# A change to a kernel

A Trainium2 kernel in raw Bass. Each change is traced through the code before it is run; then its result is given, and at the end why.

## The inputs

From the reference program:

~~~python
kernel_name = 'mk_seq_postln_d1_jaxref_r8_99b0c4'
~~~

The reference program's inputs, by name, type and shape:

~~~text
L0_attn_input_embeds: bfloat16 [8, 256, 128]
L0_attn_Wq: bfloat16 [1024, 128]
L0_attn_bq: bfloat16 [1024]
L0_attn_Wk: bfloat16 [1024, 128]
L0_attn_bk: bfloat16 [1024]
L0_attn_Wv: bfloat16 [1024, 128]
L0_attn_bv: bfloat16 [1024]
L0_attn_Wo: bfloat16 [128, 1024]
L0_attn_bo: bfloat16 [128]
L0_ffn_gate_w: float32 [128, 8]
L0_ffn_w1: float32 [8, 128, 64]
L0_ffn_b1: float32 [8, 64]
L0_ffn_w2: float32 [8, 64, 128]
L0_ffn_b2: float32 [8, 128]
~~~

## The kernel

This version passes the check below. Parts that the changes do not touch are left out, as marked.

~~~python
from contextlib import ExitStack
import concourse.bass as bass
import numpy as np
from concourse import mybir
ALU = mybir.AluOpType
ACT = mybir.ActivationFunctionType
BF16 = mybir.dt.bfloat16
F32 = mybir.dt.float32
U32 = mybir.dt.uint32
AX_X = mybir.AxisListType.X
P = 128
S = 256
HID = 128
NH = 16
DH = 64
NB = 8
TOK = NB * S
UH = 8
UNITS = NB * NH // UH
QT = S // P
EXPERTS = 8
EH = 64
NE = EXPERTS * EH // P
TC = 512
TT = TC // P
TILES = TOK // P
ROPE_BASE = 10000.0
EPS = 1e-5
EARLY = 3
M_ROW = 64
ROPE_DMAS = 8
TWO_ONES = 0x3F803F80
def columns(parts):
    at, first = {}, 0
    for name, width in parts:
# ... lines 36 to 47 stand in the diff
        def sem(name):
# ... lines 49 to 60 stand in the diff
        bo_sb = part_b("bo")[0:1, :]
        cos_sb = part_b("cos")
        sin_sb = part_b("sin")
        id_sb = part_b("ident")
        xT_sb = in_b[:, PACK_B["xT0"][0]:PACK_B["xT1"][1]]
# ... lines 66 to 93 stand in the diff
        mhalf = sb("mhalf", [P, TT], F32)
        x1 = sb("x1", [P, TILES, HID], BF16)
        x1T = sb("x1T", [HID, TOK], BF16)
# ... lines 97 to 107 left out
        exp_of = sb("exp_of", [24, NE, P], BF16)
# ... lines 109 to 137 left out
        ps_s = [bank(f"ps_s{i}") for i in range(2)]
        ps_t = [bank(f"ps_t{i}") for i in range(2)]
# ... lines 140 to 145 stand in the diff
        half_ready = sem("half_ready")
# ... lines 147 to 156 stand in the diff
        sin_ready = sem("sin_ready")
        cos_ready = sem("cos_ready")
        rope_ready = sem("rope_ready")
        qk_in = [sem(f"qk_in{i}") for i in range(4)]
        m_in = [sem(f"m_in{i}") for i in range(2)]
        v_proj = sem("v_proj")
        v_ready = sem("v_ready")
        s_ready = sem("s_ready")
        max_done = sem("max_done")
        mT_psum = sem("mT_psum")
        mT_ready = sem("mT_ready")
# ... lines 168 to 172 left out
        oT_psum = sem("oT_psum")
# ... lines 174 to 180 stand in the diff
        g_step = sem("g_step")
# ... lines 182 to 189 left out
        z_step = sem("z_step")
# ... lines 191 to 197 stand in the diff
        ROUTED = [(0, TILES - TT), (TILES - TT, TT)]
        PIECES = [(TT * tc, TT) for tc in range(TOK // TC - 1)] + [(TILES - TT, TT // 2), (TILES - TT // 2, TT // 2)]
        PIECE_BANKS = [ps_o[0], ps_o[1], ps_o[0], ps_o[1], ps_m[1]]
        LAST = NB - 1
        Z_STEPS = 4
        def maxima_at(T, i):
            u, h = (T + 1, EARLY + i) if i < UH - EARLY else (T + 2, i - (UH - EARLY))
            return [(u, h)] if 0 <= u < UNITS else []
        block = ctx.enter_context(nc.Block())
        def need(eng, s, value):
            if isinstance(value, int) and value <= 0:
# ... lines 209 to 220 stand in the diff
        def has(T):
            return dict(attend=0 <= T < UNITS, maxima=0 <= T + 1 < UNITS, value=0 <= T + 2 < UNITS,
# ... lines 223 to 254 stand in the diff
                sp.dma_start(out[:, first:first + count, :], y_sb[:, p % 2, 0:count]).then_inc(stored[p % 2], 16)
            for i in range(2):
                sp.wait_ge(stored[i], 16 * len(PIECES[i::2]))
        @block.tensor
        def _(pe):
            read_out = [None, None]
            def take(i, reader, value):
                if read_out[i] is not None:
                    pe.wait_ge(*read_out[i])
# ... lines 264 to 294 stand in the diff
                    need(pe, m_in[u % 2], it * 32 + 16 * (u // 2 + 1))
# ... lines 296 to 303 stand in the diff
                if h == 0:
                    pe.wait_ge(v_ready, n(it, 2, 2 * (u // 2), 4))
                if h % 2 == 0:
                    need(pe, norm_done, n(it, 4, u, h // 2 - 1))
# ... lines 308 to 315 left out
                mm.then_inc(pv_done, 1)
            def turn_o(b, t, it):
                take(t, oT_ready, it * 4 + 2 * b + t + 1)
                pe.wait_ge(norm_done, n(it, 4, 2 * b, 8))
                for c in range(8):
                    mm = nc.tensor.transpose(ps_m[t][:, 64 * c:64 * c + 64].bitcast(BF16),
                                             o_sb[:, b % 2, t, 2 * c:2 * c + 2, :].rearrange("p h d -> p (h d)"),
# ... lines 323 to 343 stand in the diff
                pe.wait_ge(ln_step, LN_STEPS * ((first + count) // QT))
                for t in range(count):
                    mm = nc.tensor.transpose(ps_m[X1_BANK[i]][:, 64 * t:64 * t + 64].bitcast(BF16),
                                             x1[:, first + t, :], id_sb[:])
                mm.then_inc(x1T_psum, 1)
# ... lines 349 to 386 left out
            def experts_out(tc, t):
# ... lines 388 to 398 left out
                for c in range(NE):
                    mm = nc.tensor.matmul(y, hs[:, tc % 2, c, t * P:t * P + P], w2_sb[:, c, :],
                                          start=False, stop=(c == NE - 1))
                if TT * tc + t + 1 in [first + count for first, count in PIECES]:
                    mm.then_inc(y_ready, 1)
            def slot(T, it):
                s = has(T)
                b = (T - 2) // 2
# ... lines 407 to 420 stand in the diff
                if T >= 1:
                    times_v(T - 1, 6, it)
# ... lines 423 to 429 stand in the diff
                    times_v(T - 1, 7, it)
                find_scores(2)
                if T == 15:
# ... lines 433 to 439 stand in the diff
                find_scores(3)
                if s["attend"]:
# ... lines 442 to 450 left out
                if T == 15:
# ... lines 452 to 473 stand in the diff
                    times_v(T, 3, it)
                find_scores(6)
                if s["close"]:
# ... lines 477 to 500 stand in the diff
            pe.wait_ge(split_step, 15)
            for k in range(NE * TOK // TC):
# ... lines 503 to 517 left out
            for t in range(TT):
# ... lines 519 to 524 stand in the diff
            def read_proj(u, g, a, it):
                act.wait_ge(proj_ready, n(it, 4, u, 2 * g + a + 1))
                if g == 0 and a == 0:
# ... lines 528 to 534 stand in the diff
                act.wait_ge(v_proj, n(it, 2, u, c + 1))
                nc.scalar.copy(v_sb[:, (u // 2) % 2, u % 2, UH * c:UH * c + UH, 0:DH],
                               ps_m[c][:].rearrange("p (h d) -> p h d", d=DH)).then_inc(v_ready, 1)
            def read_oT(b, t, it):
                act.wait_ge(oT_psum, it * 4 + 2 * b + t + 1)
                nc.scalar.copy(oT_sb[:, t].rearrange("p c s -> p (c s)"), ps_m[t][:].bitcast(BF16)).then_inc(oT_ready, 1)
            def exp(u, h, it):
                act.wait_ge(t_ready, n(it, UH, u, h + 1))
                need(act, pv_done, n(it, UH, u, h - 3))
                nc.scalar.activation(probs[:, h % 4].rearrange("p c s -> p (c s)"), ps_t[h % 2][:], ACT.Exp,
                                     scale=DH ** -0.5).then_inc(exp_done, 1)
            def gate_exp(r):
# ... lines 547 to 563 stand in the diff
                if s["attend"]:
                    exp(T, 2, it)
                if s["attend"]:
                    exp(T, 3, it)
                if s["close"]:
                    read_oT((T - 2) // 2, 0, it)
# ... lines 570 to 589 stand in the diff
                act.wait_ge(h_ready, k + 1)
                need(act, hs_ready, k - 2)
                nc.scalar.activation(hg[:, k % 3, :], ps_s[k % 2][:], ACT.Gelu,
                                     bias=b1_sb[:, k % NE:k % NE + 1]).then_inc(gelu_done, 1)
# ... lines 594 to 598 left out
        def _(pool):
# ... lines 600 to 604 left out
            def split(whole, rest, parts):
                step(nc.gpsimd.tensor_copy(parts(0), whole))
                step(nc.gpsimd.tensor_tensor(rest, whole, parts(0), ALU.subtract))
# ... lines 608 to 632 stand in the diff
        @block.vector
        def _(dve):
# ... lines 635 to 671 stand in the diff
                w = 16 * ((u - 2) // 2 + 1)
                need(dve, m_in[u % 2], it * 32 + w)
                nc.vector.tensor_copy(mT_sb[:, u % 2, :], ps_m[1][0:UH * QT, 0:P // 2].bitcast(BF16)).then_inc(mT_ready, 1)
            def invert_sums(u, pair, it):
                dve.wait_ge(pv_done, n(it, UH, u, 2 * pair + 2))
                o = ps_o[pair % 2][:, 0:4 * (DH + 1)].rearrange("p (k d) -> p k d", d=DH + 1)
                nc.vector.reciprocal(r_sum[:, pair % 2, :], o[:, :, DH]).then_inc(sum_inv, 1)
            def normalise(u, pair, it):
# ... lines 680 to 682 left out
                head = UH * (u % 2) + 2 * pair
                nc.vector.tensor_tensor(
                    o_sb[:, b % 2, :, head:head + 2, :].rearrange("p t h d -> p h t d"),
# ... lines 686 to 744 stand in the diff
                nc.vector.tensor_copy(x1T[:, first * P:(first + count) * P],
                                      ps_m[X1_BANK[i]][:, 0:64 * count].bitcast(BF16)).then_inc(x1T_ready, 1)
            def route(r, k):
                first, count = ROUTED[r]
# ... lines 749 to 797 left out
                last.then_inc(g_step, 1)
            def read_weights(i):
                bank, first, count = ((0, 0, 8), (1, 8, 4), (0, 12, 4))[i]
                dve.wait_ge(wtT_psum, i + 1)
                nc.vector.tensor_copy(wtT[:, first * P:(first + count) * P],
                                      ps_m[bank][0:24, 0:64 * count].bitcast(BF16)).then_inc(wtT_ready, 1)
            def slot(T, it):
                s = has(T)
                b = (T - 2) // 2
# ... lines 807 to 814 stand in the diff
# ... lines 815 to 839 left out
# ... lines 840 to 852 stand in the diff
# ... lines 853 to 856 left out
                if s["attend"]:
# ... lines 858 to 869 stand in the diff
                    route(0, 6)
                if s["maxima"]:
# ... lines 872 to 920 stand in the diff
                dve.wait_ge(w_ready, k + 1)
                dve.wait_ge(gelu_done, k + 1)
                need(dve, y_ready, tc - 1)
                nc.vector.tensor_tensor(hs[:, tc % 2, c, :], hg[:, k % 3, :], ps_t[k % 2][:],
                                        ALU.mult).then_inc(hs_ready, 1)
            def residual(p):
# ... lines 927 to 929 left out
                nc.vector.tensor_tensor(z[:, p % 2, 0:count], y, x1[:, first:first + count, :], ALU.add).then_inc(z_step, 1)
            def moments(p):
# ... lines 932 to 939 left out
                last.then_inc(z_step, 1)
                dve.wait_ge(z_step, Z_STEPS * p + 3)
                nc.vector.tensor_scalar(ve2[:, 0:count], mv2[:, 0:count, 1], EPS, None, ALU.add).then_inc(z_step, 1)
            def normed(p):
                dve.wait_ge(rs2_ready, p + 1)
                need(dve, stored[p % 2], 16 * (p // 2))
                for t in range(PIECES[p][1]):
                    last = nc.vector.tensor_scalar(y_sb[:, p % 2, t, :], z[:, p % 2, t, :], mv2[:, t, 0:1],
                                                   rs2[:, t:t + 1], ALU.subtract, ALU.mult)
# ... lines 949 to 956 stand in the diff
                    route(1, step)
# ... lines 958 to 979 left out
def kernel(L0_attn_input_embeds, L0_attn_Wq, L0_attn_bq, L0_attn_Wk, L0_attn_bk, L0_attn_Wv, L0_attn_bv,
# ... lines 981 to 993 left out
    expert_of = np.zeros((24, NE, P), bf16)
# ... lines 995 to 997 left out
    wq, wk = by_half(L0_attn_Wq), by_half(L0_attn_Wk)
    bo = np.zeros((P, HID), bf16)
    bo[0] = np.asarray(L0_attn_bo)
    b2 = np.zeros((P, HID), np.float32)
    for i in range(3):
# ... lines 1003 to 1013 stand in the diff
        "bo": bo,
        "cos": np.cos(angle).astype(bf16),
        "sin": np.sin(angle).astype(bf16),
        "ident": np.eye(P, dtype=bf16),
    }
    parts_f = {
        "gate_w": np.asarray(L0_ffn_gate_w),
        "w1": np.asarray(L0_ffn_w1).transpose(1, 0, 2),
        "b1": np.asarray(L0_ffn_b1).reshape(NE, P).T,
        "w2": np.asarray(L0_ffn_w2).reshape(NE, P, HID).transpose(1, 0, 2),
        "b2": b2,
# ... lines 1025 to 1031 stand in the diff
    }
# ... lines 1033 to 1040 left out
~~~

## The check

Each version is built for the chip and then run in the instruction-level simulator with its race detector on. The run must end, and the outputs must be finite and agree with the reference within bounds. A version can fail by a data race, a semaphore race, a deadlock, NaN or inf, wrong values, a read of memory that it has not written, or a refusal by the build. The simulator fills memory that was never written with NaN and refuses most reads of bytes that still belong to an earlier tile.

## Change 1, to the kernel above

~~~diff
--- before.py
+++ after.py
@@ -36,12 +36,12 @@
         at[name] = (first, first + width)
         first += width
     return at, first
-PACK_B, COLS_B = columns([("wqk1", 2 * 4 * P), ("wv", NH * DH), ("wqk0", 2 * 4 * P), ("bqk", 16), ("cos", S),
-                          ("sin", S), ("xT0", TC), ("xT1", TOK - TC), ("wo", 8 * HID), ("bv", 8), ("bo", HID),
-                          ("ident", P)])
+PACK_B, COLS_B = columns([("wv", NH * DH), ("wqk1", 2 * 4 * P), ("wqk01", 4 * P), ("cos", S), ("sin", S),
+                          ("wqk00", 4 * P), ("bqk", 16), ("xT0", S), ("xT1", TOK - S), ("wo", 8 * HID), ("bv", 8),
+                          ("bo", HID), ("ident", P)])
 PACK_F, COLS_F = columns([("w1", EXPERTS * EH), ("gate_w", EXPERTS), ("b1", NE), ("w2", NE * HID), ("b2", HID),
                           ("expert_id", EXPERTS)])
-def postln_block(nc, x, packed_b, packed_f, expert_of, out):
+def postln_block(nc, packed_b, packed_f, expert_of, out):
     with ExitStack() as ctx:
         def sb(name, shape, dt):
             return ctx.enter_context(nc.sbuf_tensor(name, shape, dt))
@@ -49,12 +49,13 @@
             return ctx.enter_context(nc.semaphore(name))
         in_b = sb("in_b", [P, COLS_B], BF16)
         in_f = sb("in_f", [P, COLS_F], F32)
-        x_sb = sb("x_sb", [P, TILES, HID], BF16)
         def part_b(name):
             return in_b[:, PACK_B[name][0]:PACK_B[name][1]]
         def part_f(name):
             return in_f[:, PACK_F[name][0]:PACK_F[name][1]]
-        wqk = [part_b(f"wqk{i}").rearrange("p (a c m) -> p a c m", a=2, m=P) for i in range(2)]
+        wqk = [[part_b("wqk00"), part_b("wqk01")],
+               [part_b("wqk1")[:, 0:4 * P], part_b("wqk1")[:, 4 * P:8 * P]]]
+        wqk = [[w.rearrange("p (a c m) -> p a c m", a=2, m=P) for w in of_unit] for of_unit in wqk]
         wv_sb = part_b("wv")
         wo_sb = part_b("wo").rearrange("p (c d) -> p c d", d=HID)
         bv_sb = part_b("bv")
@@ -66,28 +67,25 @@
         bqk = sb("bqk", [P, 2, 8], F32)
         bv_rep = sb("bv_rep", [P, 8, P], BF16)
         ones_row = sb("ones_row", [1, P], BF16)
-        v_bias = sb("v_bias", [P, HID], F32)
-        o_bias = sb("o_bias", [P, HID], BF16)
+        bias = sb("bias", [P, HID], F32)
+        bias_r = sb("bias_r", [P, HID], F32)
+        bias_p = sb("bias_p", [P, HID], BF16)
+        row_share = sb("row_share", [P, P], BF16)
         raw = sb("raw", [P, 2, 2, 2, 2, S], BF16)
         by_cos = sb("by_cos", [P, 2, 2, 2, S], BF16)
         by_sin = sb("by_sin", [P, 2, 2, 2, S], BF16)
         roped = sb("roped", [P, 2, 2, 2, 2, S], BF16)
-        qk = sb("qk", [P, 4, 2, UH, S], BF16)
+        qk = sb("qk", [P, 4, 2, 4, 2, S], BF16)
         v_sb = sb("v_sb", [P, 2, 2, NH, DH + 1], BF16)
-        row_max = sb("row_max", [P, 2, UH, QT], BF16)
+        row_max = sb("row_max", [P, 2, 4, 2, QT], BF16)
         mT_sb = sb("mT_sb", [UH * QT, 2, P], BF16)
         probs = sb("probs", [P, 4, QT, S], BF16)
         r_sum = sb("r_sum", [P, 2, 4], F32)
         o_sb = sb("o_sb", [P, 2, QT, NH, DH], BF16)
         oT_sb = sb("oT_sb", [P, QT, 8, P], BF16)
-        attn = sb("attn", [P, QT, HID], BF16)
-        attn_b = sb("attn_b", [P, QT, HID], BF16)
-        res = sb("res", [P, QT, HID], BF16)
         st1 = sb("st1", [P, QT, 6], F32)
         mv1 = sb("mv1", [P, QT, 2], F32)
-        mv1b = sb("mv1b", [P, QT, 2], BF16)
-        ve1 = sb("ve1", [P, QT], BF16)
-        sd1 = sb("sd1", [P, QT], BF16)
+        ve1 = sb("ve1", [P, QT], F32)
         rs1 = sb("rs1", [P, QT], F32)
         half_b = sb("half_b", [P, QT], BF16)
         warm_up = sb("warm_up", [P, QT], BF16)
@@ -140,6 +138,7 @@
         ps_o = [bank(f"ps_o{i}") for i in range(2)]
         ps_m = [bank(f"ps_m{i}") for i in range(2)]
         in_first = sem("in_first")
+        in_table = sem("in_table")
         in_second = sem("in_second")
         in_rest = sem("in_rest")
         in_late = sem("in_late")
@@ -147,10 +146,10 @@
         consts_ready = sem("consts_ready")
         bv_ready = sem("bv_ready")
         bias_ready = sem("bias_ready")
-        out_bias_ready = sem("out_bias_ready")
+        bias_read = sem("bias_read")
+        bias_step = sem("bias_step")
         pad_ready = sem("pad_ready")
-        pad_zero = sem("pad_zero")
-        pool_zero = sem("pool_zero")
+        pool_pad = sem("pool_pad")
         split_step = sem("split_step")
         proj_ready = sem("proj_ready")
         raw_ready = sem("raw_ready")
@@ -174,7 +173,7 @@
         oT_ready = sem("oT_ready")
         wo_done = sem("wo_done")
         ln_step = sem("ln_step")
-        sd_ready = sem("sd_ready")
+        rs1_ready = sem("rs1_ready")
         x1T_psum = sem("x1T_psum")
         x1T_ready = sem("x1T_ready")
         logits_ready = sem("logits_ready")
@@ -191,7 +190,7 @@
         rs2_ready = sem("rs2_ready")
         y_out = sem("y_out")
         stored = [sem(f"stored{i}") for i in range(2)]
-        LN_STEPS = 10
+        LN_STEPS = 4
         G_STEPS = 16
         X1_TURNS = [(0, 8), (8, 4), (12, 4)]
         X1_BANK = (1, 0, 1)
@@ -209,12 +208,7 @@
                 return
             eng.wait_ge(s, value)
         def run(eng, slot):
-            for T in range(-3, 1):
-                slot(T, 0)
-            with eng.Fori(0, 3) as it:
-                for T in range(1, 5):
-                    slot(T, it)
-            for T in range(13, 17):
+            for T in range(UNITS + 1):
                 slot(T, 0)
         def n(it, per_unit, units, more=0):
             return it * (4 * per_unit) + (per_unit * units + more)
@@ -223,32 +217,35 @@
                         project=0 <= T + 3 < UNITS, close=T in range(2, UNITS, 2))
         @block.sync
         def _(sp):
-            first, end = PACK_B["wqk0"][0], PACK_B["xT0"][1]
+            first, end = PACK_B["wqk00"][0], PACK_B["xT0"][1]
+            second = PACK_B["wqk01"][0]
             sp.dma_start(in_b[:, first:end], packed_b[:, first:end]).then_inc(in_first, 16)
-            sp.dma_start(in_b[:, 0:first], packed_b[:, 0:first]).then_inc(in_second, 16)
+            sp.dma_start(in_b[:, 0:second], packed_b[:, 0:second]).then_inc(in_second, 16)
             sp.dma_start(in_b[:, end:COLS_B], packed_b[:, end:COLS_B]).then_inc(in_rest, 16)
-            sp.dma_start(x_sb[:], x).then_inc(in_rest, 16)
+            def maxima_row(u):
+                sp.wait_ge(mT_ready, u + 1)
+                if u == 0:
+                    sp.wait_ge(pad_ready, 4)
+                    sp.wait_ge(pool_pad, 4)
+                sp.dma_start(qk[M_ROW:M_ROW + 1, u % 4, 0], mT_sb[:, u % 2, :]).then_inc(m_in[u % 2], 16)
+            def regroup(u):
+                sp.wait_ge(rope_ready, 2 * u + 2)
+                for g in range(4):
+                    for half in range(2):
+                        sp.dma_start(qk[32 * half:32 * half + 32, u % 4, :, g],
+                                     roped[32 * g:32 * g + 32, u % 2, half]).then_inc(qk_in[u % 4], 16)
             def slot(T, it):
                 s = has(T)
                 if s["maxima"]:
-                    u = T + 1
-                    need(sp, mT_ready, n(it, 1, u, 1))
-                    if T == -1:
-                        sp.wait_ge(pad_ready, 4)
-                    dst = qk[M_ROW:M_ROW + 1, u % 4, 0, :, :]
-                    sp.dma_start(dst, mT_sb[:, u % 2, :]).then_inc(m_in[u % 2], 16)
+                    maxima_row(T + 1)
                 if s["project"]:
-                    u = T + 3
-                    need(sp, rope_ready, n(it, 2, u, 2))
-                    for g in range(4):
-                        for half in range(2):
-                            from_g = roped[32 * g:32 * g + 32, u % 2, half].rearrange("p a j s -> p (a j) s")
-                            to = qk[32 * half:32 * half + 32, u % 4, :, :, :].rearrange(
-                                "p a (j g) s -> p (a j) g s", g=4)[:, :, g, :]
-                            sp.dma_start(to, from_g).then_inc(qk_in[u % 4], 16)
-                if T == -3:
-                    sp.dma_start(in_f[:], packed_f).then_inc(in_late, 16)
-                    sp.dma_start(exp_of[:], expert_of).then_inc(in_late, 16)
+                    regroup(T + 3)
+            regroup(0)
+            maxima_row(0)
+            regroup(1)
+            regroup(2)
+            sp.dma_start(in_f[:], packed_f).then_inc(in_late, 16)
+            sp.dma_start(exp_of[:], expert_of).then_inc(in_late, 16)
             run(sp, slot)
             for p, (first, count) in enumerate(PIECES):
                 sp.wait_ge(y_out, p + 1)
@@ -264,31 +261,45 @@
                 read_out[i] = (reader, value)
             pe.wait_ge(in_first, 16)
             def project(u, g, a, it):
-                take(a, raw_ready, n(it, 4, u, 2 * g + a + 1))
-                tok = it * (2 * S) + (u // 2) * S
+                take(1 - a, raw_ready, n(it, 4, u, 2 * g + a + 1))
+                if u == 0 and g == 1:
+                    pe.wait_ge(in_table, 16)
+                tok = (u // 2) * S
                 for half in range(2):
-                    mm = nc.tensor.matmul(ps_m[a][:, half * S:half * S + S], wqk[u % 2][:, a, 2 * g + half, :],
-                                          xT_sb[:, bass.ds(tok, S)], start=True, stop=True)
+                    mm = nc.tensor.matmul(ps_m[1 - a][:, half * S:half * S + S], wqk[u % 2][g][:, a, half, :],
+                                          xT_sb[:, tok:tok + S], start=True, stop=True)
                 mm.then_inc(proj_ready, 1)
             def value(u, c, it):
                 take(c, v_ready, n(it, 2, u, c + 1))
-                tok = it * (2 * S) + (u // 2) * S + (u % 2) * P
-                nc.tensor.matmul(ps_m[c][:], xT_sb[:, bass.ds(tok, P)], wv_sb[:, c * 512:c * 512 + 512],
+                tok = (u // 2) * S + (u % 2) * P
+                nc.tensor.matmul(ps_m[c][:], xT_sb[:, tok:tok + P], wv_sb[:, c * 512:c * 512 + 512],
                                  start=True, stop=True).then_inc(v_proj, 1)
             def maxima(u, h, it):
+                if u < 2:
+                    pe.wait_ge(rope_ready, 1 + h // 4 if u == 0 else 4)
+                    need(pe, max_done, n(0, UH, u, h - 1))
+                    rows = roped[32 * (h % 4):32 * (h % 4) + 32]
+                    for t in range(QT):
+                        for half in range(2):
+                            mm = nc.tensor.matmul(ps_s[h % 2][:, t * S:t * S + S],
+                                                  rows[:, u, half, 0, h // 4, t * P:t * P + P],
+                                                  rows[:, u, half, 1, h // 4, :],
+                                                  start=(half == 0), stop=(half == 1))
+                    mm.then_inc(s_ready, 1)
+                    return
                 if h == 0:
                     need(pe, qk_in[u % 4], it * (16 * ROPE_DMAS) + 16 * ROPE_DMAS * (u // 4 + 1))
                 need(pe, max_done, n(it, UH, u, h - 1))
                 for t in range(QT):
                     mm = nc.tensor.matmul(ps_s[h % 2][:, t * S:t * S + S],
-                                          qk[0:DH, u % 4, 0, h, t * P:t * P + P],
-                                          qk[0:DH, u % 4, 1, h, :], start=True, stop=True)
+                                          qk[0:DH, u % 4, 0, h % 4, h // 4, t * P:t * P + P],
+                                          qk[0:DH, u % 4, 1, h % 4, h // 4, :], start=True, stop=True)
                 mm.then_inc(s_ready, 1)
             def turn_maxima(u, it):
                 take(1, mT_ready, n(it, 1, u, 1))
                 pe.wait_ge(max_done, n(it, UH, u, UH))
                 nc.tensor.transpose(ps_m[1][0:UH * QT, 0:P // 2].bitcast(BF16),
-                                    row_max[:, u % 2].rearrange("p h t -> p (h t)"),
+                                    row_max[:, u % 2].rearrange("p g j t -> p (g j t)"),
                                     id_sb[:]).then_inc(mT_psum, 1)
             def scores(u, h, it):
                 if h == 0:
@@ -296,8 +307,8 @@
                 need(pe, exp_done, n(it, UH, u, h - 1))
                 for c in range(QT):
                     mm = nc.tensor.matmul(ps_t[h % 2][:, c * S:c * S + S],
-                                          qk[:, u % 4, 1, h, c * P:c * P + P],
-                                          qk[:, u % 4, 0, h, :], start=True, stop=True)
+                                          qk[:, u % 4, 1, h % 4, h // 4, c * P:c * P + P],
+                                          qk[:, u % 4, 0, h % 4, h // 4, :], start=True, stop=True)
                 mm.then_inc(t_ready, 1)
             def times_v(u, h, it):
                 pe.wait_ge(exp_done, n(it, UH, u, h + 1))
@@ -323,21 +334,26 @@
                                              id_sb[:])
                 mm.then_inc(oT_psum, 1)
             def out_proj(b, it):
-                take(0, ln_step, it * (2 * LN_STEPS) + LN_STEPS * b + 1)
-                pe.wait_ge(oT_ready, it * 4 + 2 * b + 2)
+                take(0, ln_step, LN_STEPS * b + 4)
+                pe.wait_ge(oT_ready, 2 * b + 2)
+                if b == 0:
+                    pe.wait_ge(bias_step, 5)
                 for t in range(QT):
+                    y = ps_m[0][:, t * HID:t * HID + HID]
+                    tok = b * S + t * P
+                    nc.tensor.matmul(y, row_share[:], bias_p[:], start=True, stop=False)
+                    nc.tensor.matmul(y, xT_sb[:, tok:tok + P], id_sb[:], start=False, stop=False)
                     for c in range(8):
-                        mm = nc.tensor.matmul(ps_m[0][:, t * HID:t * HID + HID], oT_sb[:, t, c, :],
-                                              wo_sb[:, c, :], start=(c == 0), stop=(c == 7))
+                        mm = nc.tensor.matmul(y, oT_sb[:, t, c, :], wo_sb[:, c, :], start=False, stop=(c == 7))
                 mm.then_inc(wo_done, 1)
             def biases():
                 pe.wait_ge(bv_ready, 1)
-                take(0, out_bias_ready, 1)
+                take(0, bias_read, 1)
+                nc.tensor.matmul(ps_m[0][:, 0:HID], ones_row[:], bo_sb[:], start=True, stop=False)
                 for c in range(8):
-                    nc.tensor.matmul(ps_m[0][:, 0:HID], bv_rep[:, c, :], wo_sb[:, c, :],
-                                     start=(c == 0), stop=(c == 7))
-                nc.tensor.matmul(ps_m[0][:, HID:2 * HID], ones_row[:], bo_sb[:],
-                                 start=True, stop=True).then_inc(bias_ready, 1)
+                    mm = nc.tensor.matmul(ps_m[0][:, 0:HID], bv_rep[:, c, :], wo_sb[:, c, :],
+                                          start=False, stop=(c == 7))
+                mm.then_inc(bias_ready, 1)
             def turn_x1(i):
                 first, count = X1_TURNS[i]
                 take(X1_BANK[i], x1T_ready, i + 1)
@@ -407,14 +423,12 @@
                 def find_scores(i):
                     for u, h in maxima_at(T, i):
                         maxima(u, h, it)
-                if T == -2:
-                    pe.wait_ge(in_second, 16)
                 find_scores(0)
                 if s["attend"]:
                     scores(T, 0, it)
                 if T == 13:
                     turn_x1(0)
-                if s["project"] and T != -1:
+                if s["project"]:
                     project(T + 3, 0, 0, it)
                 if T == 14:
                     logits(0)
@@ -423,7 +437,7 @@
                 find_scores(1)
                 if s["attend"]:
                     scores(T, 1, it)
-                if s["project"] and T != -1:
+                if s["project"]:
                     project(T + 3, 0, 1, it)
                     project(T + 3, 1, 0, it)
                 if T >= 1:
@@ -433,7 +447,7 @@
                     hidden(0)
                 if s["attend"]:
                     scores(T, 2, it)
-                if s["project"] and T != -1:
+                if s["project"]:
                     project(T + 3, 1, 1, it)
                 if s["attend"]:
                     times_v(T, 0, it)
@@ -452,22 +466,18 @@
                     turn_weights(0)
                 if s["attend"]:
                     scores(T, 4, it)
-                if T == -2:
-                    project(2, 0, 0, it)
-                    project(2, 0, 1, it)
-                    project(2, 1, 0, it)
-                    project(2, 1, 1, it)
                 if T == 15:
                     turn_weights(1)
                 if s["attend"]:
                     times_v(T, 2, it)
+                if s["value"]:
+                    value(T + 2, 0, it)
+                    value(T + 2, 1, it)
                 find_scores(5)
                 if s["attend"]:
                     scores(T, 5, it)
                 if s["maxima"]:
                     turn_maxima(T + 1, it)
-                if T == -2:
-                    biases()
                 if T == 15:
                     hidden(1)
                 if s["attend"]:
@@ -477,24 +487,28 @@
                     out_proj(b, it)
                 if s["attend"]:
                     scores(T, 6, it)
-                if s["value"]:
-                    value(T + 2, 0, it)
-                    value(T + 2, 1, it)
+                if T == 0:
+                    biases()
                 if s["attend"]:
                     times_v(T, 4, it)
                 find_scores(7)
                 if s["attend"]:
                     scores(T, 7, it)
                     times_v(T, 5, it)
-            for T in range(-3, 1):
-                slot(T, 0)
-            with pe.Fori(0, 3) as it:
-                read_out[:] = [(v_ready, n(it, 2, 2, 1)), (v_ready, n(it, 2, 2, 2))]
-                for T in range(1, 5):
-                    slot(T, it)
-            read_out[:] = [(v_ready, 2 * 14 + 1), (v_ready, 2 * 14 + 2)]
-            for T in range(13, 17):
-                slot(T, 0)
+            for i in range(4):
+                project(0, i // 2, i % 2, 0)
+            pe.wait_ge(in_second, 16)
+            for h in range(UH):
+                if h == 4:
+                    pe.wait_ge(in_rest, 16)
+                project(1 + h // 4, h // 2 % 2, h % 2, 0)
+                maxima(0, h, 0)
+            turn_maxima(0, 0)
+            for c in range(4):
+                value(c // 2, c % 2, 0)
+            for h in range(EARLY):
+                maxima(1, h, 0)
+            run(pe, slot)
             turn_o(LAST, 0, 0)
             turn_o(LAST, 1, 0)
             pe.wait_ge(wtT_ready, 2)
@@ -519,6 +533,8 @@
                 experts_out(TOK // TC - 1, t)
         @block.scalar
         def _(act):
+            first, end = PACK_B["wqk01"][0], PACK_B["sin"][1]
+            act.dma_start(in_b[:, first:end], packed_b[:, first:end]).then_inc(in_table, 16)
             act.wait_ge(half_ready, 1)
             nc.scalar.copy(warm_up[:], half_b[:])
             act.wait_ge(consts_ready, 1)
@@ -528,7 +544,7 @@
                     need(act, rope_ready, n(it, 2, u - 2, 2))
                 for half in range(2):
                     chunk = 4 * (u % 2) + 2 * g + half
-                    last = nc.scalar.activation(raw[:, u % 2, g, a, half, :], ps_m[a][:, half * S:half * S + S],
+                    last = nc.scalar.activation(raw[:, u % 2, g, a, half, :], ps_m[1 - a][:, half * S:half * S + S],
                                                 ACT.Identity, bias=bqk[:, a, chunk:chunk + 1])
                 last.then_inc(raw_ready, 1)
             def read_value(u, c, it):
@@ -547,17 +563,23 @@
                 act.wait_ge(g_step, G_STEPS * r + 2)
                 first, count = ROUTED[r]
                 nc.scalar.activation(g_e[:, first:first + count], g_sh[:, first:first + count], ACT.Exp).then_inc(g_exp, 1)
+            def repeat_bv():
+                act.wait_ge(in_rest, 16)
+                nc.scalar.copy(bv_rep[:], bv_sb[:].unsqueeze(2).broadcast_to([P, 8, P])).then_inc(bv_ready, 1)
+            def read_bias():
+                act.wait_ge(bias_ready, 1)
+                nc.scalar.copy(bias[:], ps_m[0][:, 0:HID]).then_inc(bias_read, 1)
             def slot(T, it):
                 s = has(T)
                 if s["attend"]:
                     exp(T, 0, it)
                 if T == 14:
                     gate_exp(0)
-                if s["project"] and T != -1:
+                if s["project"]:
                     read_proj(T + 3, 0, 0, it)
                 if s["attend"]:
                     exp(T, 1, it)
-                if s["project"] and T != -1:
+                if s["project"]:
                     read_proj(T + 3, 0, 1, it)
                     read_proj(T + 3, 1, 0, it)
                     read_proj(T + 3, 1, 1, it)
@@ -570,20 +592,23 @@
                     read_oT((T - 2) // 2, 1, it)
                 if s["attend"]:
                     exp(T, 4, it)
-                if T == -2:
-                    read_proj(2, 0, 0, it)
-                    read_proj(2, 0, 1, it)
-                    read_proj(2, 1, 0, it)
-                    read_proj(2, 1, 1, it)
-                if s["attend"]:
-                    exp(T, 5, it)
                 if s["value"]:
                     read_value(T + 2, 0, it)
                     read_value(T + 2, 1, it)
                 if s["attend"]:
+                    exp(T, 5, it)
+                if s["attend"]:
                     exp(T, 6, it)
+                if T == 0:
+                    read_bias()
                 if s["attend"]:
                     exp(T, 7, it)
+            for u in range(3):
+                for i in range(4):
+                    read_proj(u, i // 2, i % 2, 0)
+            repeat_bv()
+            for c in range(4):
+                read_value(c // 2, c % 2, 0)
             run(act, slot)
             act.wait_ge(in_late, 2 * 16)
             for k in range(NE * TOK // TC):
@@ -608,25 +633,37 @@
                 step(nc.gpsimd.tensor_copy(parts(1), rest))
                 step(nc.gpsimd.tensor_tensor(rest, rest, parts(1), ALU.subtract))
                 step(nc.gpsimd.tensor_copy(parts(2), rest))
-            def deviation(b, it):
-                pool.wait_ge(ln_step, it * (2 * LN_STEPS) + LN_STEPS * b + 7)
-                nc.gpsimd.tensor_tensor(sd1[:], ve1[:], half_b[:], ALU.pow).then_inc(sd_ready, 1)
+            def inverse_deviation(b):
+                pool.wait_ge(ln_step, LN_STEPS * b + 3)
+                nc.gpsimd.tensor_tensor(rs1[:], ve1[:], mhalf[:, 0:QT], ALU.pow).then_inc(rs1_ready, 1)
+            def split_bias():
+                pool.wait_ge(bias_read, 1)
+                nc.gpsimd.tensor_copy(bias_p[:], bias[:]).then_inc(bias_step, 1)
+                pool.wait_ge(bias_step, 1)
+                nc.gpsimd.tensor_tensor(bias_r[64:P], bias[64:P], bias_p[64:P], ALU.subtract).then_inc(bias_step, 1)
+                pool.wait_ge(bias_step, 2)
+                nc.gpsimd.tensor_copy(bias_p[64:P], bias_r[64:P]).then_inc(bias_step, 1)
+                pool.wait_ge(bias_step, 3)
+                nc.gpsimd.tensor_tensor(bias_r[96:P], bias_r[96:P], bias_p[96:P], ALU.subtract).then_inc(bias_step, 1)
+                pool.wait_ge(bias_step, 4)
+                nc.gpsimd.tensor_copy(bias_p[96:P], bias_r[96:P]).then_inc(bias_step, 1)
             def slot(T, it):
                 s = has(T)
                 if s["close"]:
-                    deviation((T - 2) // 2, it)
+                    inverse_deviation((T - 2) // 2)
+                if T == 0:
+                    split_bias()
                 if T == 13:
                     pool.wait_ge(in_late, 2 * 16)
                     split(g_sb[:], g_r[:], lambda i: g_p[:, i, :])
                     split(w1_sb[:], w1_r[:], lambda i: w1_p[:, i, :])
                     split(b2_sb[:], b2_r[:], lambda i: b2_p[:, i, :])
             for i in range(2, 4):
-                nc.gpsimd.memset(qk[M_ROW:P, i].rearrange("p a h s -> p (a h s)").bitcast(U32), 0).then_inc(pool_zero, 1)
-                pool.wait_ge(pool_zero, i - 1)
-            pool.wait_ge(in_first, 16)
-            pool.wait_ge(consts_ready, 1)
+                q_pad, k_pad = [qk[M_ROW:P, i, a].rearrange("p g j s -> p (g j s)").bitcast(U32) for a in range(2)]
+                nc.gpsimd.memset(q_pad, 0).then_inc(pool_pad, 1)
+                nc.gpsimd.memset(k_pad, TWO_ONES).then_inc(pool_pad, 1)
             run(pool, slot)
-            deviation(LAST, 0)
+            inverse_deviation(LAST)
             for p, (first, count) in enumerate(PIECES):
                 pool.wait_ge(z_step, Z_STEPS * (p + 1))
                 nc.gpsimd.tensor_tensor(rs2[:, 0:count], ve2[:, 0:count], mhalf[:, 0:count], ALU.pow).then_inc(rs2_ready, 1)
@@ -635,37 +672,53 @@
             nc.vector.memset(half_b[:], 0.5).then_inc(half_ready, 1)
             nc.vector.memset(mhalf[:], -0.5)
             nc.vector.memset(ones_row[:], 1.0)
+            nc.vector.memset(row_share[0:64], 1 / 64)
+            nc.vector.memset(row_share[64:P], 1 / 32)
             nc.vector.memset(v_sb[:].rearrange("p b c h d -> p (b c h) d")[:, :, DH:DH + 1], 1.0)
             for i in range(2):
-                q_pad, k_pad = [qk[M_ROW:P, i, a].rearrange("p h s -> p (h s)").bitcast(U32) for a in range(2)]
-                nc.vector.memset(q_pad, 0)
-                nc.vector.memset(k_pad, 0).then_inc(pad_zero, 1)
+                q_pad, k_pad = [qk[M_ROW:P, i, a].rearrange("p g j s -> p (g j s)").bitcast(U32) for a in range(2)]
+                nc.vector.memset(q_pad, 0).then_inc(pad_ready, 1)
+                nc.vector.memset(k_pad, TWO_ONES).then_inc(pad_ready, 1)
             dve.wait_ge(in_first, 16)
             nc.vector.tensor_copy(bqk[:], part_b("bqk").rearrange("p (a c) -> p a c", a=2)).then_inc(consts_ready, 1)
-            def times(u, g, it, by, table, done):
-                dve.wait_ge(raw_ready, n(it, 4, u, 2 * g + 2))
-                nc.vector.tensor_tensor(
-                    by[:, g].rearrange("p a h s -> p (a h) s"), raw[:, u % 2, g].rearrange("p a h s -> p (a h) s"),
-                    table[:].unsqueeze(1).broadcast_to([P, 4, S]), ALU.mult).then_inc(done, 1)
-            def times_cos(u, g, it):
-                need(dve, rope_ready, n(it, 2, u - 1, g + 1))
-                times(u, g, it, by_cos, cos_sb, cos_ready)
-            def times_sin(u, g, it):
-                times(u, g, it, by_sin, sin_sb, sin_ready)
-            def rope(u, g, it):
-                dve.wait_ge(cos_ready, n(it, 2, u, g + 1))
-                dve.wait_ge(sin_ready, n(it, 2, u, g + 1))
-                if g == 0:
-                    w = 16 * ROPE_DMAS * ((u - 2) // 4 + 1)
-                    need(dve, qk_in[(u - 2) % 4], it * (16 * ROPE_DMAS) + w)
-                r, c, s = roped[:, u % 2, :, :, g, :], by_cos[:, g], by_sin[:, g]
-                nc.vector.tensor_tensor(r[:, 0], c[:, :, 0, :], s[:, :, 1, :], ALU.subtract)
-                nc.vector.tensor_tensor(r[:, 1], c[:, :, 1, :], s[:, :, 0, :], ALU.add).then_inc(rope_ready, 1)
+            dve.wait_ge(in_table, 16)
+            def products(u, gs, by, table, done):
+                dve.wait_ge(raw_ready, 4 * u + 2 * gs.stop)
+                by_rows = by[:, gs].rearrange("p g a h s -> p (g a h) s")
+                nc.vector.tensor_tensor(by_rows, raw[:, u % 2, gs].rearrange("p g a h s -> p (g a h) s"),
+                                        table[:].unsqueeze(1).broadcast_to([P, 4 * (gs.stop - gs.start), S]),
+                                        ALU.mult).then_inc(done, 1)
+            def rotate(u, gs, half):
+                r = roped[:, u % 2, half, :, gs, :].rearrange("p a g s -> p g a s")
+                c, s = by_cos[:, gs, :, half, :], by_sin[:, gs, :, 1 - half, :]
+                return nc.vector.tensor_tensor(r, c, s, (ALU.subtract, ALU.add)[half])
+            def rope_first(g):
+                products(0, slice(g, g + 1), by_cos, cos_sb, cos_ready)
+                products(0, slice(g, g + 1), by_sin, sin_sb, sin_ready)
+                dve.wait_ge(cos_ready, g + 1)
+                dve.wait_ge(sin_ready, g + 1)
+                rotate(0, slice(g, g + 1), 0)
+                rotate(0, slice(g, g + 1), 1).then_inc(rope_ready, 1)
+            def rope(u, k):
+                both = slice(0, 2)
+                if k == 0:
+                    dve.wait_ge(rope_ready, 2 * u)
+                    products(u, both, by_cos, cos_sb, cos_ready)
+                if k == 1:
+                    products(u, both, by_sin, sin_sb, sin_ready)
+                if k == 2:
+                    dve.wait_ge(cos_ready, u + 2)
+                    dve.wait_ge(sin_ready, u + 2)
+                    if u >= 2:
+                        dve.wait_ge(qk_in[(u - 2) % 4], 16 * ROPE_DMAS * ((u - 2) // 4 + 1))
+                    rotate(u, both, 0).then_inc(rope_ready, 1)
+                if k == 3:
+                    rotate(u, both, 1).then_inc(rope_ready, 1)
             def row_maxima(u, h, it):
                 dve.wait_ge(s_ready, n(it, UH, u, h + 1))
                 if h == 0:
                     need(dve, mT_psum, n(it, 1, u - 2, 1))
-                nc.vector.tensor_reduce(row_max[:, u % 2, h, :], ps_s[h % 2][:].rearrange("p (t s) -> p t s", s=S),
+                nc.vector.tensor_reduce(row_max[:, u % 2, h % 4, h // 4, :], ps_s[h % 2][:].rearrange("p (t s) -> p t s", s=S),
                                         AX_X, ALU.max, negate=True).then_inc(max_done, 1)
             def read_mT(u, it):
                 dve.wait_ge(mT_psum, n(it, 1, u, 1))
@@ -686,59 +739,24 @@
                     o[:, :, 0:DH].rearrange("p (h t) d -> p h t d", t=QT),
                     r_sum[:, pair % 2, :].rearrange("p (h t) -> p h t", t=QT).unsqueeze(3).broadcast_to([P, 2, QT, DH]),
                     ALU.mult).then_inc(norm_done, 1)
-            def ln_one_wait(b, it, k):
-                dve.wait_ge(ln_step, it * (2 * LN_STEPS) + (LN_STEPS * b + k))
-            def ln_one(b, it, k):
-                def to(k):
-                    ln_one_wait(b, it, k)
+            def ln_one(b, k):
                 if k == 1:
-                    dve.wait_ge(wo_done, it * 2 + b + 1)
-                    nc.vector.tensor_tensor(attn[:], ps_m[0][:, 0:QT * HID].rearrange("p (t d) -> p t d", d=HID),
-                                            v_bias[:].unsqueeze(1).broadcast_to([P, QT, HID]),
-                                            ALU.add).then_inc(ln_step, 1)
+                    dve.wait_ge(wo_done, b + 1)
+                    for t in range(QT):
+                        last = nc.vector.bn_stats(st1[:, t, :], ps_m[0][:, t * HID:t * HID + HID])
                 if k == 2:
-                    to(1)
-                    nc.vector.tensor_tensor(attn_b[:], attn[:], o_bias[:].unsqueeze(1).broadcast_to([P, QT, HID]),
-                                            ALU.add).then_inc(ln_step, 1)
-                if k == 3:
-                    to(2)
-                    nc.vector.tensor_tensor(res[:], attn_b[:], x_sb[:, bass.ds(it * 4 + QT * b, QT), :],
-                                            ALU.add).then_inc(ln_step, 1)
-                if k == 4:
-                    to(3)
-                    for t in range(QT):
-                        last = nc.vector.bn_stats(st1[:, t, :], res[:, t, :])
-                    last.then_inc(ln_step, 1)
-                if k == 5:
-                    if b == LAST:
-                        to(4)
+                    dve.wait_ge(ln_step, LN_STEPS * b + 1)
                     for t in range(QT):
                         last = nc.vector.bn_aggr(mv1[:, t, :], st1[:, t, :])
-                    last.then_inc(ln_step, 1)
-                if k == 6:
-                    to(5)
-                    nc.vector.tensor_copy(mv1b[:], mv1[:]).then_inc(ln_step, 1)
-                if k == 7:
-                    to(6)
-                    nc.vector.tensor_scalar(ve1[:], mv1b[:, :, 1], EPS, None, ALU.add).then_inc(ln_step, 1)
-                if k == 8:
+                if k == 3:
+                    dve.wait_ge(ln_step, LN_STEPS * b + 2)
+                    last = nc.vector.tensor_scalar(ve1[:], mv1[:, :, 1], EPS, None, ALU.add)
+                if k == 4:
+                    dve.wait_ge(rs1_ready, b + 1)
                     for t in range(QT):
-                        last = nc.vector.tensor_scalar(attn[:, t, :], res[:, t, :], mv1b[:, t, 0:1], None,
-                                                       ALU.subtract)
-                    last.then_inc(ln_step, 1)
-                if k == 9:
-                    dve.wait_ge(sd_ready, it * 2 + b + 1)
-                    nc.vector.reciprocal(rs1[:], sd1[:]).then_inc(ln_step, 1)
-                if k == 10:
-                    to(9)
-                    for t in range(QT):
-                        to_x1 = x1[:, bass.ds(it * 4 + QT * b + t, 1), :].rearrange("p o d -> p (o d)")
-                        last = nc.vector.tensor_scalar(to_x1, attn[:, t, :], rs1[:, t:t + 1], None, ALU.mult)
-                    last.then_inc(ln_step, 1)
-            def read_biases():
-                dve.wait_ge(bias_ready, 1)
-                nc.vector.tensor_copy(v_bias[:], ps_m[0][:, 0:HID])
-                nc.vector.tensor_copy(o_bias[:], ps_m[0][:, HID:2 * HID]).then_inc(out_bias_ready, 1)
+                        last = nc.vector.tensor_scalar(x1[:, QT * b + t, :], ps_m[0][:, t * HID:t * HID + HID],
+                                                       mv1[:, t, 0:1], rs1[:, t:t + 1], ALU.subtract, ALU.mult)
+                last.then_inc(ln_step, 1)
             def read_x1T(i):
                 first, count = X1_TURNS[i]
                 dve.wait_ge(x1T_psum, i + 1)
@@ -807,8 +825,6 @@
                 def find_maxima(i):
                     for u, h in maxima_at(T, i):
                         row_maxima(u, h, it)
-                if T == -1:
-                    dve.wait_ge(out_bias_ready, 1)
                 find_maxima(0)
                 if T == 15:
                     route(0, 10)
@@ -840,13 +856,7 @@
                 if T == 14:
                     route(0, 3)
                 if s["project"]:
-                    times_cos(T + 3, 0, it)
-                    times_sin(T + 3, 0, it)
-                if s["project"] and T == -3:
-                    rope(0, 0, it)
-                    times_cos(0, 1, it)
-                    times_sin(0, 1, it)
-                    rope(0, 1, it)
+                    rope(T + 3, 0)
                 if T == 14:
                     route(0, 4)
                 if s["attend"]:
@@ -858,12 +868,8 @@
                     normalise(T, 0, it)
                 if T == 15:
                     read_weights(1)
-                if s["project"] and T >= -2:
-                    rope(T + 3, 0, it)
-                    times_cos(T + 3, 1, it)
-                if T == -2:
-                    times_sin(T + 3, 1, it)
-                    rope(T + 3, 1, it)
+                if s["project"]:
+                    rope(T + 3, 1)
                 find_maxima(5)
                 if T == 14:
                     route(0, 5)
@@ -872,49 +878,41 @@
                     read_mT(T + 1, it)
                 if s["attend"]:
                     invert_sums(T, 1, it)
-                if s["project"] and T >= -1:
-                    times_sin(T + 3, 1, it)
-                if T == -2:
-                    read_biases()
+                if s["project"]:
+                    rope(T + 3, 2)
                 find_maxima(6)
-                if s["close"]:
-                    ln_one(b, it, 1)
-                if s["project"] and T >= -1:
-                    rope(T + 3, 1, it)
-                if s["close"]:
-                    ln_one(b, it, 2)
+                if s["project"]:
+                    rope(T + 3, 3)
                 if s["attend"]:
                     normalise(T, 1, it)
                 if T == 14:
                     route(0, 7)
                 if s["close"]:
-                    ln_one(b, it, 3)
+                    ln_one(b, 1)
                 find_maxima(7)
                 if s["close"]:
-                    ln_one(b, it, 4)
+                    ln_one(b, 2)
                 if T == 14:
                     route(0, 8)
                 if s["close"]:
-                    ln_one_wait(b, it, 4)
+                    ln_one(b, 3)
                 if s["attend"]:
                     invert_sums(T, 2, it)
-                if s["close"]:
-                    ln_one(b, it, 5)
-                    ln_one(b, it, 6)
-                    ln_one(b, it, 7)
                 if T == 14:
                     route(0, 9)
                 if s["close"]:
-                    ln_one(b, it, 8)
-                    ln_one(b, it, 9)
-                    ln_one(b, it, 10)
-                if T == -3:
-                    dve.wait_ge(in_rest, 2 * 16)
-                    nc.vector.tensor_copy(bv_rep[:], bv_sb[:].unsqueeze(2).broadcast_to([P, 8, P])).then_inc(bv_ready, 1)
-                    for i in range(4):
-                        k_ones = qk[M_ROW:M_ROW + 1, i, 1].rearrange("p h s -> p (h s)").bitcast(U32)
-                        dve.wait_ge((pad_zero, pool_zero)[i // 2], 1 + i % 2)
-                        nc.vector.memset(k_ones, TWO_ONES).then_inc(pad_ready, 1)
+                    ln_one(b, 4)
+            rope_first(0)
+            rope_first(1)
+            for h in range(UH):
+                row_maxima(0, h, 0)
+            read_mT(0, 0)
+            for k in range(4):
+                rope(1, k)
+            for h in range(EARLY):
+                row_maxima(1, h, 0)
+            for k in range(4):
+                rope(2, k)
             run(dve, slot)
             def weigh(k):
                 tc, c = k // NE, k % NE
@@ -949,8 +947,8 @@
                 last.then_inc(y_out, 1)
             for k in range(NE * TOK // TC):
                 weigh(k)
-                for step in {2: (1,), 3: (2, 3, 4, 5, 6, 7, 8), 4: (9, 10)}.get(k, ()):
-                    ln_one(LAST, 0, step)
+                for step in {2: (1, 2, 3), 3: (4,)}.get(k, ()):
+                    ln_one(LAST, step)
                 if k == 5:
                     read_x1T(2)
                 for step in {6: (1, 2), 8: (3, 4, 5, 6), 9: (7, 8, 9, 10, 11), 10: (12, 13, 14, 15, 16)}.get(k, ()):
@@ -1003,11 +1001,12 @@
         b2[EXPERTS * i:EXPERTS * i + EXPERTS] = np.asarray(L0_ffn_b2)
     xT = x.T
     parts_b = {
-        "wqk0": np.stack([wq[:, 0:4], wk[:, 0:4]], 1),
-        "wqk1": np.stack([wq[:, 4:8], wk[:, 4:8]], 1),
+        "wqk00": np.stack([wq[:, 0:2], wk[:, 0:2]], 1),
+        "wqk01": np.stack([wq[:, 2:4], wk[:, 2:4]], 1),
+        "wqk1": np.stack([np.stack([wq[:, 4 + 2 * g:6 + 2 * g], wk[:, 4 + 2 * g:6 + 2 * g]], 1) for g in range(2)], 1),
         "bqk": np.stack([by_half(L0_attn_bq)[0].T, by_half(L0_attn_bk)[0].T], 1),
-        "xT0": xT[:, :TC],
-        "xT1": xT[:, TC:],
+        "xT0": xT[:, :S],
+        "xT1": xT[:, S:],
         "wv": np.asarray(L0_attn_Wv).T,
         "wo": np.asarray(L0_attn_Wo).T.reshape(8, P, HID).transpose(1, 0, 2),
         "bv": np.asarray(L0_attn_bv).reshape(8, P).T,
@@ -1025,7 +1024,6 @@
         "expert_id": np.tile(np.arange(EXPERTS, dtype=np.float32), (P, 1)),
     }
     arrays = {
-        "x": np.ascontiguousarray(x.reshape(TILES, P, HID).transpose(1, 0, 2)),
         "packed_b": np.concatenate([parts_b[k].reshape(P, -1) for k in PACK_B], 1),
         "packed_f": np.concatenate([parts_f[k].reshape(P, -1) for k in PACK_F], 1),
         "expert_of": expert_of,
~~~

### Trace

1. The hunks, in order:
 - PACK_B is reordered to wv, wqk1, wqk01, cos, sin, wqk00, bqk, xT0 (256 columns), xT1 and the rest. `x` and `x_sb` go.
 - `wqk` becomes a nested list. `bias`, `bias_r`, `bias_p` and `row_share` are added; `qk` and `row_max` gain g, j axes; `ve1` becomes F32.
 - New semaphores: `in_table`, `bias_read`, `bias_step`, `pool_pad`, `rs1_ready`. LN_STEPS goes from 10 to 4.
 - `run` unrolls T from 0 to 16.
 - SP gets `maxima_row`, `regroup` and a prologue.
 - PE: `project` uses bank `1 - a`; `maxima` for u < 2 reads `roped`; `qk` indices change; `out_proj` folds in bias and residual; a prologue is added.
 - ACT issues a table DMA, repeats bv and reads the bias.
 - Pool gets `inverse_deviation`, `split_bias` and pad memsets.
 - DVE gets `products`, `rotate`, `rope_first`, `rope`, a four-step `ln_one` and a prologue.
 - The host packing follows the new names.

2. Input loads. Offsets are wv 0, wqk1 1024, wqk01 2048, cos 2560, sin 2816, wqk00 3072, bqk 3584, xT0 3600 to 3856. `in_first` covers 3072:3856, `in_second` 0:2048, `in_table` 2048:3072, `in_rest` from 3856. Is each read covered? PE waits `in_first`, then `in_table` at `u == 0 and g == 1`, `in_second` before project(1), and `in_rest` at h == 4, before project(2) reads tokens 256 and up. DVE waits `in_table` before cos and sin; ACT's `repeat_bv` waits `in_rest`. The ranges neither overlap nor leave gaps.

3. DVE rope counts. `rope_first` gives `cos_ready` 1 and 2, `rope_ready` 1 and 2. `rope(1, k)` waits `rope_ready` 2, then `cos_ready` 3 = u + 2, and leaves `rope_ready` 4. `rope(2, k)` waits 4, then `cos_ready` 4, then `qk_in[0]` at 128, and leaves 6. The last, u = 15, waits 30 and leaves 32. `products` waits `raw_ready` 4u + 4 for both halves, matching four `read_proj` per unit. Counts agree.

4. Is `roped` overwritten while maxima of units 0 and 1 still read it? `rope(2, 2)` follows `row_maxima(0, 0..7)` on DVE, each of which waited `s_ready`. `rope(3, 2)` stands after `find_maxima(5)` at T = 0, and `maxima_at(0, 0..4)` gives (1, 3) to (1, 7), so unit 1 is read by then. Closed by those `s_ready` waits.

5. Row-tiled matmuls: `rows = roped[32 * (h % 4):...]` starts at 0, 32, 64 or 96, with both operands on the same partitions, which is legal. The Trainium skill's PSUM page says writes from different row tiles into one bank and quadrant collide. Heads h and h + 1 use different `ps_s` banks. Head h + 2 shares the bank of h but waits `max_done` of h + 1 items, so the earlier writes were already read. No overlap.

6. Pads: DVE fills slots 0 and 1, Pool slots 2 and 3. SP waits `pad_ready` 4 and `pool_pad` 4 before the first `maxima_row`, and PE receives that through `m_in`. The row order (g j t) of `row_max` matches (g j s) of `qk` with s = 128t + p. Closed.

7. Bias path. `biases()` at T = 0 waits `bv_ready` and the old reader of bank 0; ACT reads the bank after exp 6; Pool takes five steps. Shares: 64 rows × 1/64 give the leading part, rows 64:96 × 1/32 the first remainder, rows 96:128 × 1/32 the next. The sum is right. PE waits `bias_step` 5. `row_share` is memset on DVE long before the `max_done` values PE waits for.

8. `ln_one`: steps give `ln_step` 4b + 1 to 4b + 4. Pool waits 4b + 3, DVE waits `rs1_ready` b + 1, and PE reuses bank 0 after 4b + 4. At T = 2 `ln_one(b, 4)` follows `invert_sums(T, 2)`, which needs heads 0 to 5; PE issues `times_v(T, 5)` at the slot's end with no wait on `ln_step` after `out_proj`. The next bank 0 user, project(T + 3, 0, 1) of slot T + 1, waits it. No cycle.

9. `qk` itself. Who orders `regroup(u)` before the readers? The writers are `sp.dma_start(qk[32 * half:32 * half + 32, u % 4, :, g], ...).then_inc(qk_in[u % 4], 16)`, eight DMAs, 128 when complete. The only PE wait on `qk_in` is in `maxima`, at `need(pe, qk_in[u % 4], ...)`, placed after the new branch `if u < 2: ... return`. Units 0 and 1 therefore never reach it. `scores` reads `qk[:, u % 4, 1, h % 4, h // 4, ...]` on all 128 partitions. Its waits are `need(pe, m_in[u % 2], ...)` at h == 0 and `exp_done`. The diff hunks and the kept line leave no gap in that head, so no hidden wait sits there.

10. Does `m_in[0]` carry the order for unit 0? SP issues `regroup(0)`, then `maxima_row(0)` after `mT_ready` 1 and the pads. SP never waits on `qk_in`. The two are different DMAs on one queue, and the Trainium skill's DMA page states that a later DMA's completion does not mean an earlier one's writes landed; only the earlier one's own semaphore does. The row DMA touches row 64, a different range, and so gives no coverage of rows 0:64.

11. Does another path carry it? The one early waiter on `qk_in[0]` is DVE, in `rope(2, 2)`. DVE's prologue is `rope_first(0)`, `rope_first(1)`, `row_maxima(0, *)`, `read_mT`, `rope(1, *)`, `row_maxima(1, 0..2)`, `rope(2, *)`. Before scores(0, 0), PE's strongest DVE waits are `rope_ready` 4 (after `rope(1, 3)`) and, in maxima(1, 3), `max_done` 8 + 2 = 10, which is `row_maxima(1, 1)`. Both come before `rope(2, 2)`. ACT's waits reaching PE, `raw_ready` for unit 2 and `v_ready` for unit 0, rest on `rope_ready` 2 at most. `exp_done` is needed at n = -1, which is skipped. So scores(0, 0) reads `qk[0:64, 0]` with nothing ordering it after `regroup(0)`.

12. Unit 1: scores(1, 0) comes in slot 1 after find_scores(0), which runs maxima(2, 3) with `max_done` 16 + 2 = 18, that is `row_maxima(2, 1)`. DVE runs that in `find_maxima(6)` at T = 0, after `rope(3, 2)` waited `qk_in[1]` at 128. That unit is ordered transitively. From unit 2 on, `maxima` waits directly.

13. Weighing: layout, rope counts, PSUM reuse, bias and LN steps close. The one remaining fault is unit 0: eight DMA writes into `qk[0:64, 0]` and the PE reads of scores(0, 0) share bytes with no semaphore chain. By time the DMAs probably land long before, so values would likely be right, but a detector that follows semaphores meets it at the first scores. The doubt left is whether same-queue DMAs count as ordered there. The forecast is a data race on `qk`.

Verdict before the run: it fails with a data race (chance of passing: 20 in 100).

### Result

The version passed the check. It also gave the right result on a Trainium2 chip.

## Why change 1 passed

A near version failed with a data race:

~~~text
RaceCondition: Single-core race (core 0)
READ(in_b) without proper synchronization with prior op WRITE(in_b) that updates in_rest to 16, but this READ only waited on in_rest >= 0. The prior op is SDMA packets on HWDGE queue of SP (qSPDynamicHW) engines 0,1,2,3,4,5,6,7,8,9,10,11,12,13,14,15 (#2 on engine 0).
Prior Instruction I-54 :  SP DMACopy out=[dt.bfloat16@in_b_set+3856:[[6936, 128], [1, 3080]]] in=[dt.bfloat16@in_packed_b_set+3856:[[6936, 128], [1, 3080]]] queue=qSPDynamicHW mode=Copy oob_is_err=True cce_op=AluOpType.bypass single_packet=False ant_dge_precooked=True  update:S[in_rest]+=16
[cut]
~~~

From that version to this one:

~~~diff
--- before.py
+++ after.py
@@ -500,7 +500,8 @@
             pe.wait_ge(in_second, 16)
             for h in range(UH):
+                if h == 4:
+                    pe.wait_ge(in_rest, 16)
                 project(1 + h // 4, h // 2 % 2, h % 2, 0)
                 maxima(0, h, 0)
-            pe.wait_ge(in_rest, 16)
             turn_maxima(0, 0)
             for c in range(4):
~~~

The easiest break is the third prologue projection reading tokens that have not been loaded. `project(1 + h // 4, ...)` becomes `project(2, ...)` at `h == 4`; its `tok` is 256, and `xT0` holds 256 columns, so the read falls in `xT1`, loaded under `in_rest`. Directly before it stands `if h == 4: pe.wait_ge(in_rest, 16)`.

The near version had that wait after the loop. Its message names I-54, writing 3080 columns from 3856, which is `end:COLS_B`, and a READ of `in_b` that waited only on `in_rest >= 0`. The reader is not named; likely it is the `project(2, 0, 0, 0)` matmul. The rule comes from the message and the code.

The `scores(0, 0)` read of `qk` also holds. SP issues `regroup(0)` before `maxima_row(0)`, and PE waits on `m_in`. The Trainium skill's DMA page says a semaphore increment is a strongly ordered write, landing after every earlier write from that SDMA engine, across its queues. `regroup` spans 32 partitions, hence 16 engines. The row DMA has 16 source partitions and one contiguous 2048-element destination, so likely 16 engines too; then a full `m_in` count covers `regroup(0)`. That engine count was not printed.

The trace in hindsight. Step 10 went wrong: "a later DMA's completion does not mean an earlier one's writes landed; only the earlier one's own semaphore does". The page's statement is narrower. Its example is a later k = 1 DMA, which says nothing about the other 15 engines; on each engine the DMA does use, the increment follows all earlier writes. The step never worked out k for either DMA. The shapes `qk[32 * half:32 * half + 32, ...]` and `mT_sb[:, u % 2, :]`, the latter of `UH * QT` = 16 partitions, with SP's order, would have shown that `m_in` probably suffices.

Step 11 rightly found no path through `qk_in[0]` but then concluded "nothing ordering it", which rests on step 10. Step 13 repeated this and named the open doubt without settling it.

Step 2 did reach the load that failed in the near version and closed it correctly on the `h == 4` wait. Step 12's order for unit 1 recounts correctly.

To carry over. When a direct DMA wait is dropped, check whether a later DMA on the same queue that is still waited on was issued afterwards and uses every SDMA engine of the earlier one. When prologue work is interleaved, place each input wait before the first index that crosses into that load.
